# A change to a kernel

A Trainium2 kernel in raw Bass. Each change is traced through the code before it is run; then its result is given, and at the end why.

## The inputs

From the reference program:

~~~python
kernel_name = 'mk_conv_attn_hybrid_d2_conv_nchw256_r4_4fe627'
~~~

The reference program's inputs, by name, type and shape:

~~~text
x: float32 [4, 64, 16, 16]
L0_conv_wq: float32 [8, 64]
L0_conv_bq: float32 [8]
L0_conv_wk: float32 [8, 64]
L0_conv_bk: float32 [8]
L0_conv_wv: float32 [8, 64]
L0_conv_bv: float32 [8]
L0_conv_wo: float32 [64, 8]
L0_conv_bo: float32 [64]
L1_attn_Wcq: float32 [64, 24]
L1_attn_q_norm_w: float32 [24]
L1_attn_Wq_nope: float32 [24, 512]
L1_attn_Wq_rope: float32 [24, 256]
L1_attn_Wckv: float32 [64, 32]
L1_attn_kv_norm_w: float32 [32]
L1_attn_Wk_nope: float32 [32, 512]
L1_attn_Wv: float32 [32, 512]
L1_attn_Wk_rope: float32 [64, 16]
L1_attn_W_imp: float32 [64, 1]
L1_attn_Wsel_k: float32 [64, 768]
L1_attn_Wsel_v: float32 [64, 512]
L1_attn_Wwin_k: float32 [64, 768]
L1_attn_Wwin_v: float32 [64, 512]
L1_attn_Wgate: float32 [64, 3]
L1_attn_Wproj: float32 [512, 64]
L1_ffn_U_i: float32 [64, 64]
L1_ffn_V_i: float32 [64, 64]
L1_ffn_b_i: float32 [64]
L1_ffn_U_f: float32 [64, 64]
L1_ffn_V_f: float32 [64, 64]
L1_ffn_b_f: float32 [64]
L1_ffn_U_c: float32 [64, 64]
L1_ffn_V_c: float32 [64, 64]
L1_ffn_b_c: float32 [64]
L1_ffn_U_o: float32 [64, 64]
L1_ffn_V_o: float32 [64, 64]
L1_ffn_b_o: float32 [64]
~~~

## The kernel

This version passes the check below. Parts that the changes do not touch are left out, as marked.

~~~python
from contextlib import ExitStack
import concourse.bass as bass
from concourse import mybir
F32 = mybir.dt.float32
BF16 = mybir.dt.bfloat16
ALU = mybir.AluOpType
ACT = mybir.ActivationFunctionType
AX = mybir.AxisListType
NB, CH, T = 4, 64, 256
INNER = 8
NH, NOPE, ROPE, VD = 16, 32, 16, 32
HD = NOPE + ROPE
RQ, RKV = 24, 32
WINDOW, KEEP = 32, 128
NP = NH // 2
TB = T // 128
MAXROW, ROPEROW = 32, 48
NGRP = NH // 4
CQ, CKV, IMP, GATE = 0, RQ, RQ + RKV, RQ + RKV + 1
NCAT = GATE + 3
QROW, ONEROW, KROW = CH, CH + RQ, CH + 32
SCALE = float(HD) ** -0.5
FIRST = ("pair", "ident", "wqk", "bqk", "wv2", "wo9", "bv9")
STEPS = 8
QN = 64
NC = T // QN
NW = NC * NB
NG = NW * NP
START = 88
def conv_attn_lstm(nc, d, out):
    with ExitStack() as ctx:
        def sb(name, shape, dt=F32):
            return ctx.enter_context(nc.sbuf_tensor(name, shape, dt))
        def sem(name):
            return ctx.enter_context(nc.semaphore(name))
        K1 = [sb(f"K1{i}", [128, NB, NP, 128]) for i in range(TB)]
        KW = [sb(f"KW{i}", [128, NB, NP, 128]) for i in range(TB)]
        KS = sb("KS", [128, NB, NP, KEEP])
        QB = [sb(f"QB{i}", [128, NB, NP, 2 * QN]) for i in range(2)]
        V1 = [sb(f"V1{i}", [128, NB, NH * VD]) for i in range(TB)]
        VW = [sb(f"VW{i}", [128, NB, NH * VD]) for i in range(TB)]
        VS = sb("VS", [128, NB, NH * VD])
# ... lines 43 to 75 left out
        ident, ones = c["ident"], c["ones"]
        WX, WY, WK = (sb(n, [128, NP, 128]) for n in ("WX", "WY", "WK"))
        WV = sb("WV", [128, NH * VD])
        wsv = WK[0:CH, 0:4, :].rearrange("p g n -> p (g n)")
        krw = WK[0:CH, 4, :]
        CQT, SQT, KT = (sb(n, [128, T]) for n in ("CQT", "SQT", "KT"))
        ident16 = sb("ident16", [128, 128], BF16)
        masks16 = sb("masks16", [128, QN + 128], BF16)
        first16 = sb("first16", [128, 2 * QN], BF16)
# ... lines 85 to 95 left out
        csum = sb("csum", [128, NB * TB])
        crec = sb("crec", [128, NB * TB])
        x1 = sb("x1", [128, NB * TB, CH])
        x2 = sb("x2", [128, NB, CH])
        xn = tok[:, :, 0:CH]
        xm = sb("xm", [128, NB, CH])
        bn = sb("bn", [128, NB * TB, 6])
        mv = sb("mv", [128, NB * TB, 2])
        rstd = sb("rstd", [128, NB * TB])
        tokT = sb("tokT", [128, NB, T])
# ... lines 106 to 112 left out
        rank = sb("rank", [128, NB * TB])
        sel = sb("sel", [128, NB, TB])
        pos = sb("pos", [128, TB, NB])
        ra, rb = sb("ra", [128, 2, NB * QN]), sb("rb", [128, 2, NB * QN])
        krp = sb("krp", [128, NB, QN])
        nm, den, rec = (sb(n, [128, 4, 3]) for n in ("nm", "den", "rec"))
        E = sb("E", [128, 4, 512])
        xsT = E[0:CH, 0, :].rearrange("p (b n) -> p b n", b=NB)
        ET = sb("ET", [128, 2, 512])
        OT = sb("OT", [128, 2, NGRP * QN])
        xn2T = sb("xn2T", [CH + 1, T, NB])
        x2T = WY[0:CH].rearrange("p g n -> p (g n)").rearrange("p (b n) -> p b n", b=NB)
        hh = sb("hh", [128, 2 * STEPS, NB])
# ... lines 126 to 128 left out
        bank = [ctx.enter_context(nc.psum_tensor(f"bank{i}", [128, 512], F32)) for i in range(8)]
# ... lines 130 to 132 left out
        S = {n: sem(n) for n in names}
        block = ctx.enter_context(nc.Block())
        D = {"loads": 21 + 18}
        A_ = {"exp": 0, "cpt1": 9, "cpt3": 10, "gate": 11}
        E_BANK, P_BANK = (6, 7, 0, 1), (2, 3, 4, 5)
        S_BANK, T_BANK, O_BANK, LB, PJ = (0, 1, 5), 2, 3, 4, (6, 7)
        Y_AT = 256
        CELL = slice(64, 128)
        ALONE, OB = 192, 0
        def segments(ch):
            n = QN * (ch + 1)
            w = QN if ch == 0 else 128
            return [slice(0, n), slice(n, n + w), slice(n + w, n + w + KEEP)]
        def halves(ch):
            s = segments(ch)
            return [((0, 1), slice(0, s[1].stop)), ((2,), s[2])] if ch == 0 else \
                [((1, 2), slice(s[1].start, s[2].stop)), ((0,), s[0])]
        def blocks(ch):
            s = segments(ch)
            b = [(slice(128 * i, min(128 * i + 128, s[0].stop)), V1[i], min(128, s[0].stop - 128 * i))
                 for i in range(ch // 2 + 1)]
            b.append((s[1], VW[ch // 3], s[1].stop - s[1].start))
            b.append((s[2], VS, KEEP))
            return b
        uses = []
        def use(kind, i, ch, ring):
            at = ring[sum(u[3] in ring for u in uses) % len(ring)]
            uses.append((kind, i, ch, at))
        VALUES = ("V1", "VW", "VX", "VS", "X2T")
# ... lines 162 to 166 left out
        BEFORE = len(uses)
        plain = [[("Q", 0), ("kr", 0)], [("Q", 1), ("KW", 0)], [("K1", 0), ("Q", 2)], [("Q", 3), ("KW", 1)],
                 [("K1", 1), ("Q", 4)], [("Q", 5), ("KW", 2)], [("K1", 2), ("Q", 6)], [("Q", 7), ("KW", 3)],
                 [("K1", 3)]]
        mixed = [[("Q", 0), ("kr", 0)], [("Q", 1), ("KW", 0)], [("K1", 0), ("VW", 0)], [("Q", 2), ("VW", 1)],
                 [("Q", 3), ("KW", 1)], [("K1", 1), ("VW", 2)], [("Q", 4), ("VW", 3)], [("Q", 5), ("KW", 2)],
                 [("K1", 2), ("Q", 6)], [("Q", 7), ("KW", 3)], [("K1", 3), ("V1", 0)], [("V1", 1), ("V1", 2)],
                 [("V1", 3)]]
        M_AT, X_AT, SUM_AT, R_AT, T_AT, EV_AT, PV_AT = 2, 3, 5, 6, 10, 11, 12
        def due(h, later):
            g = (h - later) // 2
            return [g] if (h - later) % 2 == 0 and 0 <= g < NG else []
        def o_at(w):
            return 2 * (NP * w + NP - 1) + PV_AT + 1
        def tail_at(ch):
            return o_at(NB * ch + NB - 1) + 2
        issued, free_at = {}, 0
        waiting = [(ch, pair) for ch in (1, 2, 3) for pair in (mixed if ch == 2 else plain)]
        waiting = [(64 * ch - 62, [(kind, n, ch) for kind, n in pair], 4 if ch == 2 else 6) for ch, pair in waiting]
        waiting += [(16 * (NB + b) + 29, [("VX", b, 2)], 4) for b in range(NB)]
        waiting.sort(key=lambda u: u[0])
        for h in range(4 * 2 * NB * NP + START):
            asked = [(kind, ch, ch) for ch in range(NC) for kind, later in (("X2T", 1), ("XNT", 7))
                     if h == tail_at(ch) + later]
            near = [ch for ch in range(NC) for later in (1, 7) if 0 <= tail_at(ch) + later - h <= 2]
            if waiting and h % 2 == 1 and not near and h >= max(free_at, waiting[0][0]):
                _, asked, every = waiting.pop(0)
                free_at = h + every
            issued[h] = list(range(len(uses), len(uses) + len(asked)))
            for what in asked:
                use(*what, PJ)
        assert not waiting
        def taken_by(values, n):
            return sum((u[0] in VALUES) == values for u in uses[:n])
        def until(kind, ch):
            return max(n for n, u in enumerate(uses) if u[0] == kind and u[2] == ch) + 1
        def taken_in(h):
            return issued.get(h - 1, [])[:1] + issued.get(h - 2, [])[1:2]
        def at(g):
            w = g // NP
            return w // NB, w % NB, g % NP
        def rows(ch):
            return slice(QN * (ch % 2), QN * (ch % 2) + QN)
        def tokens(ch):
            return slice(QN * ch, QN * ch + QN)
        PE = {n: i + 1 for i, n in enumerate(
# ... lines 213 to 231 left out
        def _(pool):
# ... lines 233 to 268 left out
            def queries(n):
# ... lines 270 to 275 left out
                for i in range(2):
                    r = slice(64 * i, 64 * i + 64)
                    if i == 1:
                        pool.wait_ge(S["pq"], 2 * u + 1)
                    nc.gpsimd.tensor_tensor(
                        QB[ch % 2][r, :, p, QN * i:QN * i + QN], ra[r, u % 2, :].rearrange("p (b n) -> p b n", b=NB),
                        rb[r, u % 2, :].rearrange("p (b n) -> p b n", b=NB), ALU.add).then_inc(S["pq"], 1)
                pool.wait_ge(S["pq"], 2 * u + 2)
            def normalise(g):
                pool.wait_ge(S["rc"], g + 1)
# ... lines 286 to 313 left out
        def _(dve):
# ... lines 315 to 319 left out
            def after(value):
                dve.wait_ge(S["dve"], value)
            def link(ins):
                after(inc(ins))
# ... lines 324 to 328 left out
            def rsqrt_turn(y, x, n, r=slice(0, 128)):
                t = rtmp[r, 0:n]
                link(v.scalar_tensor_tensor(out=t, in0=y, scalar=-0.5, in1=y, op0=ALU.mult, op1=ALU.mult))
                link(v.tensor_tensor(t, t, x, ALU.mult))
                link(v.scalar_tensor_tensor(out=y, in0=t, scalar=1.5, in1=y, op0=ALU.add, op1=ALU.mult))
# ... lines 334 to 477 left out
            def halved(o, p):
                return o.rearrange("p (i b n) -> p i b n", i=p, b=NB)
            def project(n):
                kind, i, ch, at_bank = uses[n]
                o = bank[at_bank]
                dve.wait_ge(S["pj_ready"], n + 1)
                if kind == "KS":
                    v.tensor_tensor(KS[:, :, i, :], o[:, :].rearrange("p (b n) -> p b n", b=NB),
                                    KT[:, 0:KEEP].unsqueeze(1).broadcast_to([128, NB, KEEP]),
                                    ALU.mult).then_inc(S["pjd"], 1)
                    return
                if kind == "XNT":
                    v.tensor_copy(xn2T[0:CH, tokens(ch), :].rearrange("p t b -> p b t"),
                                  o[0:CH, 0:256].rearrange("p (b n) -> p b n", b=NB)).then_inc(S["pjd"], 1)
                    return
                here = slice(QN * (ch % 2), QN * (ch % 2) + QN)
                if kind == "kr":
                    v.tensor_tensor(krp[:, :, :], o[:, 0:NB * QN].rearrange("p (b n) -> p b n", b=NB),
                                    KT[:, tokens(ch)].unsqueeze(1).broadcast_to([128, NB, QN]),
                                    ALU.mult).then_inc(S["pjd"], 1)
                elif kind == "KW":
                    for j in range(2):
                        ins = v.tensor_tensor(KW[ch // 2][:, :, 2 * i + j, here], halved(o[:, :], 2)[:, j],
                                              KT[:, tokens(ch)].unsqueeze(1).broadcast_to([128, NB, QN]), ALU.mult)
                    ins.then_inc(S["pjd"], 1)
                elif kind == "K1":
                    if i == 0:
                        dve.wait_ge(S["pjd"], taken_by(False, n))
                    for j in range(2):
                        ins = v.tensor_tensor(K1[ch // 2][:, :, 2 * i + j, here], halved(o[:, :], 2)[:, j],
                                              krp[:, :, :], ALU.add)
                    ins.then_inc(S["pjd"], 1)
                else:
                    u = sum(w[0] == "Q" for w in uses[:n])
                    if u >= 2:
                        dve.wait_ge(S["pq"], 2 * u - 2)
                    for j, (t, table) in enumerate(((ra, CQT), (rb, SQT))):
                        ins = v.tensor_tensor(t[:, u % 2, :].rearrange("p (b n) -> p b n", b=NB), halved(o[:, :], 2)[:, j],
                                              table[:, tokens(ch)].unsqueeze(1).broadcast_to([128, NB, QN]), ALU.mult)
                    ins.then_inc(S["pjd"], 1)
            def maxima(g, part):
                ch = at(g)[0]
                if part == 0:
                    dve.wait_ge(S["s_ready"], g + 1)
                if ch == 1:
                    idx, cols = (0, 1, 2), slice(0, 384)
                else:
                    idx, cols = halves(ch)[part]
                if ch != 1 or part == 0:
                    ins = v.tensor_reduce(nm[:, g % 4, idx[0]:idx[-1] + 1],
                                          bank[S_BANK[g % 3]][:, cols].rearrange("p (s n) -> p s n", s=len(idx)),
                                          AX.X, ALU.max, negate=True)
                    if ch == 1 or part == 1:
                        ins.then_inc(S["mx"], 1)
            def sums(g):
                idx, cols = halves(at(g)[0])[0]
                dve.wait_ge(S["ex"], 2 * g + 1)
                v.tensor_reduce(den[:, g % 4, idx[0]:idx[-1] + 1],
                                E[:, g % 4, cols].rearrange("p (s n) -> p s n", s=2), AX.X, ALU.add
                                ).then_inc(S["dn"], 1)
            def reciprocals(g):
                dve.wait_ge(S["dn"], g + 1)
                dve.wait_ge(S["ex"], 2 * g + 2)
                v.reciprocal(rec[:, g % 4, :], den[:, g % 4, :]).then_inc(S["rc"], 1)
                ch = at(g)[0]
                if ch == 0:
                    dve.wait_ge(S["rc"], g + 1)
                    cols = segments(ch)[2]
                    v.tensor_scalar(E[:, g % 4, cols], E[:, g % 4, cols], rec[:, g % 4, 2:3], None,
                                    ALU.mult).then_inc(S["nv"], 1)
            def outputs(w):
                dve.wait_ge(S["pv"], NGRP * (w + 1))
                v.tensor_copy(OT[:, w % 2, :], bank[O_BANK][:, 0:Y_AT]).then_inc(S["od"], 1)
            def residual(w):
                ch, b = w // NB, w % NB
                r, a = rows(ch), TB * b + ch // 2
                dve.wait_ge(S["yr"], w + 1)
                v.tensor_tensor(x2[r, b, :], x1[r, a, :], bank[O_BANK][r, Y_AT:Y_AT + CH], ALU.add).then_inc(S["x2_done"], 1)
                dve.wait_ge(S["x2_done"], w + 1)
                link(v.bn_stats(bn[r, b, :], x2[r, b, :]))
                link(v.bn_aggr(mv[r, b, :], bn[r, b, :]))
            def tail(ch, step):
                r = rows(ch)
                if step == 0:
                    link(v.tensor_scalar(vare[r, 0:NB], mv[r, 0:NB, 1], 1e-5, None, ALU.add))
                    rsqrt_start(rstd[r, 0:NB], vare[r, 0:NB], NB, r)
                elif step <= 3:
                    rsqrt_turn(rstd[r, 0:NB], vare[r, 0:NB], NB, r)
                elif step <= 5:
                    for b in (0, 1) if step == 4 else (2, 3):
                        v.tensor_scalar(xm[r, b, :], x2[r, b, :], mv[r, b, 0:1], rstd[r, b:b + 1],
                                        ALU.subtract, ALU.mult).then_inc(S["ln_done"], 1)
            def step_start(t):
                prev = (t - 1) % (2 * STEPS)
                dve.wait_ge(S["h_ready"], t + 1)
                v.scalar_tensor_tensor(out=scan[:, 18:30:3], in0=hh[0:CH, prev, :], scalar=0.5,
                                       in1=bank[LB][CELL, 66:76:3], op0=ALU.mult,
                                       op1=ALU.mult).then_inc(S["hc_ready"], 1)
            def step_cell(t):
                dve.wait_ge(S["hc_ready"], t + 1)
                dve.wait_ge(S["t_gate"], t + 1)
                v.tensor_tensor_scan(bank[LB][CELL, 64:76], scan[:, 0:12], scan[:, 16:28], 0.0, ALU.mult,
                                     ALU.add).then_inc(S["c_new"], 1)
# ... lines 581 to 593 left out
            for h in range(START + T):
# ... lines 595 to 597 left out
                for part in range(2):
                    for g in due(h, M_AT + part):
                        maxima(g, part)
                for n in taken_in(h):
                    if uses[n][0] not in VALUES:
                        project(n)
                for w in range(NW):
# ... lines 605 to 607 left out
                        residual(w)
                if t >= 0:
                    step_cell(t)
                for g in due(h, SUM_AT):
                    sums(g)
                for g in due(h, R_AT):
                    reciprocals(g)
                for ch in range(NC):
                    if 1 <= h - tail_at(ch) <= 6:
                        tail(ch, h - tail_at(ch) - 1)
                if t >= 0:
                    step_end(t)
        @block.scalar
        def _(act):
# ... lines 622 to 655 left out
            def exponentials(g, part):
                ch = at(g)[0]
                act.wait_ge(S["mx"], g + 1)
                if part == 0 and g >= 4:
                    act.wait_ge(S["tr"], g - 3)
                for i in halves(ch)[part][0]:
                    cols = segments(ch)[i]
                    kept = {"accum_out": den[:, g % 4, i:i + 1]} if part == 1 else {}
                    ins = a_.activation(E[:, g % 4, cols], bank[S_BANK[g % 3]][:, cols], ACT.Exp,
                                        bias=nm[:, g % 4, i:i + 1], **kept)
                ins.then_inc(S["ex"], 1)
            def turned(g):
                cols = slice(0, 128 * len(blocks(at(g)[0])))
                act.wait_ge(S["tr"], g + 1)
                if g >= 2:
                    act.wait_ge(S["pv"], (g - 2) // 2 + 1)
                a_.activation(ET[:, g % 2, cols], bank[T_BANK][:, cols], ACT.Copy).then_inc(S["eva"], 1)
            def step_gates(t):
                act.wait_ge(S["g_in"], t + 1)
                n = 2 if t >= ALONE else 3
                o = 4 * n * (t % STEPS)
                a_.activation(scan[:, 2:2 + 14 * n].rearrange("p (g x) -> p g x", g=n)[:, :, 0:12:3],
                              bank[LB][0:CH, o:o + 4 * n].rearrange("p (g b) -> p g b", g=n),
                              ACT.Tanh).then_inc(S["t_gate"], 1)
                if t >= ALONE:
                    act.wait_ge(S["o_in"], t - ALONE + 1)
                    o = 4 * (t % STEPS)
                    a_.activation(scan[:, 30:42:3], bank[OB][0:CH, o:o + 4], ACT.Tanh)
            def step_cell(t):
                act.wait_ge(S["c_new"], t + 1)
                a_.activation(bank[LB][CELL, 80:84], bank[LB][CELL, 66:76:3], ACT.Tanh,
                              scale=0.5).then_inc(S["t_cell"], 1)
# ... lines 688 to 690 left out
            for h in range(START + T):
                t = h - START
                if t >= 0:
                    step_gates(t)
                for g in due(h, EV_AT):
                    turned(g)
                if t >= 0:
                    step_cell(t)
                for part in range(2):
# ... lines 700 to 705 left out
        def _(pe):
            mm, tr = nc.tensor.matmul, nc.tensor.transpose
            def part(out, lhsT, rhs, start):
                return mm(out, lhsT, rhs, start=start, stop=True, skip_group_check=True)
            def done(name, ins):
                ins.then_inc(S["pe"], 1)
                order.append(name)
                assert len(order) == PE[name], name
# ... lines 714 to 798 left out
            for a in range(8):
                n = part(bank[3][0:CH, KEEP * (a // 2):KEEP * (a // 2) + KEEP], xn[:, a, :], diag[:, a, :], a == 0)
            done("selT", n)
            def project(n):
                kind, i, ch, at_bank = uses[n]
                o = bank[at_bank]
                same = [m for m in range(n) if uses[m][3] == at_bank]
                if same:
                    values = uses[same[-1]][0] in VALUES
                    pe.wait_ge(S["pja" if values else "pjd"], taken_by(values, same[-1] + 1))
                low, high = slice(0, CH), slice(CH, 128)
                here = slice(128 * (ch // 2), 128 * (ch // 2) + 128)
                if kind in ("X2T", "XNT"):
                    r = rows(ch)
                    if kind == "XNT":
                        pe.wait_ge(S["ln_done"], NB * (ch + 1))
                    else:
                        pe.wait_ge(S["x2_done"], NB * (ch + 1))
                    for b in range(NB):
                        last = tr(o[0:CH, QN * b:QN * b + QN], xm[r, b, :] if kind == "XNT" else x2[r, b, :], ident[r, r])
                elif kind == "kr":
                    last = part(o[:, 0:NB * QN], krw, tokT[low, :, tokens(ch)], True)
                elif kind == "Q":
                    for j, w in enumerate((WX, WY)):
                        last = part(o[:, 256 * j:256 * j + 256], w[high, i, :], tokT[high, :, tokens(ch)], j == 0)
                elif kind == "KW":
                    for j in range(2):
                        last = part(o[:, 256 * j:256 * j + 256], WX[low, 2 * i + j, :], tokT[low, :, tokens(ch)], j == 0)
                elif kind == "K1":
                    for j in range(2):
                        last = part(o[:, 256 * j:256 * j + 256], WK[high, 2 * i + j, :], tokT[high, :, tokens(ch)], j == 0)
                elif kind == "KS":
                    last = part(o[:, :], WY[low, i, :], xsT[:, :, :], True)
                elif kind == "V1":
                    last = part(o[:, :], tokT[high, i, here], WV[high, :], True)
                elif kind == "VW":
                    last = part(o[:, :], tokT[low, i, here], WV[low, :], True)
                elif kind == "VX":
                    last = part(o[:, :], tokT[low, i, QN:QN + 128], WV[low, :], True)
                else:
                    last = part(o[:, :], xsT[:, i, :], wsv, True)
                last.then_inc(S["pj_ready"], 1)
            def scores(g, half):
                ch, b, p = at(g)
                o, (s1, sw, ss) = bank[S_BANK[g % 3]], segments(ch)
                q = QB[ch % 2][:, b, p, :]
                if half == 0:
                    if p == 0 and b == 0:
                        pe.wait_ge(S["pjd"], taken_by(False, until("K1", ch) if ch else BEFORE))
                        pe.wait_ge(S["pq"], 2 * NP * (ch + 1))
                    if g == 2:
                        pe.wait_ge(S["pja"], taken_by(True, BEFORE))
                    if g >= 3:
                        pe.wait_ge(S["ex"], 2 * g - 4)
                    mask = first16 if ch == 0 else masks16
                    part(o[:, s1.stop - QN:sw.stop], ident16[:, :], mask[:, :], True)
                    if ch == 2:
                        part(o[:, sw.start:sw.start + QN], q, KW[0][:, b, p, QN:], False)
                        part(o[:, sw.start + QN:sw.stop], q, KW[1][:, b, p, 0:QN], False)
                    else:
                        part(o[:, sw], q, KW[ch // 2][:, b, p, 0:sw.stop - sw.start], False)
                    part(o[:, ss], q, KS[:, b, p, :], False)
                else:
                    first = min(s1.stop, 128)
                    last = part(o[:, 0:first], q, K1[0][:, b, p, 0:first], False)
                    if s1.stop > 128:
                        last = part(o[:, 128:s1.stop], q, K1[1][:, b, p, 0:s1.stop - 128], False)
                    last.then_inc(S["s_ready"], 1)
            def transposes(g):
                ch = at(g)[0]
                pe.wait_ge(S["nz"], g + 1)
                if ch == 0:
                    pe.wait_ge(S["nv"], g + 1)
                if g >= 1:
                    pe.wait_ge(S["eva"], g)
                for i, (cols, _, n) in enumerate(blocks(ch)):
                    last = tr(bank[T_BANK][0:n, 128 * i:128 * i + 128], E[:, g % 4, cols], ident[:, :])
                last.then_inc(S["tr"], 1)
            def outputs(q):
                g = 2 * q
                ch, b, p = at(g)
                w = g // NP
                pe.wait_ge(S["eva"], g + 2)
                if ch == 2 and p == 0:
                    pe.wait_ge(S["pja"], taken_by(True, [u[:2] for u in uses].index(("VX", b)) + 1))
                if g == 0:
                    pe.wait_ge(S["pja"], taken_by(True, BEFORE))
                if p == 0:
                    pe.wait_ge(S["x2_done"], w)
                cols = slice(QN * (p // 2), QN * (p // 2) + QN)
                for i, (_, val, n) in enumerate(blocks(ch)):
                    for j in range(4):
                        at_ = 128 * i + QN * (j % 2)
                        head = 2 * p + j
                        last = part(bank[O_BANK][32 * j:32 * j + 32, cols], val[0:n, b, VD * head:VD * head + VD],
                                    ET[0:n, j // 2, at_:at_ + QN], i == 0 and p == 0)
                last.then_inc(S["pv"], 1)
            def project_out(w):
                pe.wait_ge(S["od"], w + 1)
                for i in range(NGRP):
                    last = part(bank[O_BANK][rows(w // NB), Y_AT:Y_AT + CH], OT[:, w % 2, QN * i:QN * i + QN],
                                c["wproj"][:, i, :], i == 0)
                last.then_inc(S["yr"], 1)
            def gate_inputs(o, k, gates):
                n = len(gates)
                for i, g in enumerate(gates):
                    part(o[0:CH, 0:4 * n * STEPS].rearrange("p (t g b) -> p t g b", g=n, b=NB)[:, :, i, :],
                         u_half[:, g, :], xn2T[:, k * STEPS:k * STEPS + STEPS, :], i == 0)
# ... lines 907 to 919 left out
            def next_inputs(t):
                if t >= 1:
                    pe.wait_ge(S["t_gate"], t)
                if t % QN == 0:
                    pe.wait_ge(S["pjd"], taken_by(False, until("XNT", t // QN)))
                gate_inputs(bank[LB], t // STEPS, (0, 1) if t >= ALONE else (0, 1, 2))
            pe.wait_ge(S["tok_ready"], 1)
            pe.wait_ge(S["xs_ready"], 1)
            pe.wait_ge(S["pool_c"], D["weights"])
            for n in range(BEFORE):
                project(n)
            for h in range(START + T):
                t = h - START
                if t >= 0:
                    step(t)
                for g in due(h, PV_AT):
                    if g % 2 == 1:
                        outputs(g // 2)
                for i in range(2):
                    for g in due(h, i):
                        scores(g, i)
                for g in due(h, T_AT):
                    transposes(g)
                for w in range(NW):
                    if o_at(w) + 1 == h:
                        project_out(w)
                for n in issued.get(h, ()):
                    project(n)
                if t >= -1 and (t + 1) % STEPS == 0 and t + 1 < T:
                    next_inputs(t + 1)
def _host(inputs):
# ... lines 951 to 981 left out
    kr = heads(KROW, None, np.repeat(i["L1_attn_Wk_rope"][:, None], NH, 1), 0)
    a["wkr"] = np.ascontiguousarray(kr[:, :, 0, :].transpose(1, 0, 2))
    for n, src, one in (("ww", "Wwin_k", 2), ("ws", "Wsel_k", 1)):
# ... lines 985 to 1005 left out
    low = f(-1e30)
# ... lines 1007 to 1015 left out
def kernel(**inputs):
# ... lines 1017 to 1020 left out
    d = {k: nc.dram_tensor(k + "_dram", v.shape, mybir.dt.from_np(v.dtype), kind="ExternalInput").ap()
         for k, v in arrays.items()}
    out = nc.dram_tensor("out_dram", (NB, CH, T), F32, kind="ExternalOutput").ap()
# ... lines 1024 to 1027 left out
~~~

## The check

Each version is built for the chip and then run in the instruction-level simulator with its race detector on. The run must end, and the outputs must be finite and agree with the reference within bounds. A version can fail by a data race, a semaphore race, a deadlock, NaN or inf, wrong values, a read of memory that it has not written, or a refusal by the build. The simulator fills memory that was never written with NaN and refuses most reads of bytes that still belong to an earlier tile.

## Change 1, to the kernel above

~~~diff
--- before.py
+++ after.py
@@ -26,7 +26,8 @@
 NC = T // QN
 NW = NC * NB
 NG = NW * NP
-START = 88
+START = 85
+STREAM, ALONE_STREAM = 3600, 1536
 def conv_attn_lstm(nc, d, out):
     with ExitStack() as ctx:
         def sb(name, shape, dt=F32):
@@ -78,7 +79,8 @@
         WV = sb("WV", [128, NH * VD])
         wsv = WK[0:CH, 0:4, :].rearrange("p g n -> p (g n)")
         krw = WK[0:CH, 4, :]
-        CQT, SQT, KT = (sb(n, [128, T]) for n in ("CQT", "SQT", "KT"))
+        CST, KT = sb("CST", [128, 2, T]), sb("KT", [128, T])
+        CQT, SQT = CST[:, 0, :], CST[:, 1, :]
         ident16 = sb("ident16", [128, 128], BF16)
         masks16 = sb("masks16", [128, QN + 128], BF16)
         first16 = sb("first16", [128, 2 * QN], BF16)
@@ -96,7 +98,6 @@
         csum = sb("csum", [128, NB * TB])
         crec = sb("crec", [128, NB * TB])
         x1 = sb("x1", [128, NB * TB, CH])
-        x2 = sb("x2", [128, NB, CH])
         xn = tok[:, :, 0:CH]
         xm = sb("xm", [128, NB, CH])
         bn = sb("bn", [128, NB * TB, 6])
@@ -113,13 +114,13 @@
         rank = sb("rank", [128, NB * TB])
         sel = sb("sel", [128, NB, TB])
         pos = sb("pos", [128, TB, NB])
-        ra, rb = sb("ra", [128, 2, NB * QN]), sb("rb", [128, 2, NB * QN])
+        rab = sb("rab", [128, 2, 2, NB * QN])
         krp = sb("krp", [128, NB, QN])
         nm, den, rec = (sb(n, [128, 4, 3]) for n in ("nm", "den", "rec"))
         E = sb("E", [128, 4, 512])
         xsT = E[0:CH, 0, :].rearrange("p (b n) -> p b n", b=NB)
-        ET = sb("ET", [128, 2, 512])
-        OT = sb("OT", [128, 2, NGRP * QN])
+        ET = sb("ET", [128, 3, 512])
+        OT = sb("OT", [128, NGRP * QN])
         xn2T = sb("xn2T", [CH + 1, T, NB])
         x2T = WY[0:CH].rearrange("p g n -> p (g n)").rearrange("p (b n) -> p b n", b=NB)
         hh = sb("hh", [128, 2 * STEPS, NB])
@@ -138,7 +139,7 @@
         S_BANK, T_BANK, O_BANK, LB, PJ = (0, 1, 5), 2, 3, 4, (6, 7)
         Y_AT = 256
         CELL = slice(64, 128)
-        ALONE, OB = 192, 0
+        ALONE, OB = 184, 0
         def segments(ch):
             n = QN * (ch + 1)
             w = QN if ch == 0 else 128
@@ -147,6 +148,11 @@
             s = segments(ch)
             return [((0, 1), slice(0, s[1].stop)), ((2,), s[2])] if ch == 0 else \
                 [((1, 2), slice(s[1].start, s[2].stop)), ((0,), s[0])]
+        def summed(ch):
+            s = segments(ch)
+            return ((2,), s[2]) if ch >= 2 else halves(ch)[0]
+        def sum_at(ch):
+            return 4 if ch >= 2 else 5
         def blocks(ch):
             s = segments(ch)
             b = [(slice(128 * i, min(128 * i + 128, s[0].stop)), V1[i], min(128, s[0].stop - 128 * i))
@@ -168,11 +174,11 @@
         plain = [[("Q", 0), ("kr", 0)], [("Q", 1), ("KW", 0)], [("K1", 0), ("Q", 2)], [("Q", 3), ("KW", 1)],
                  [("K1", 1), ("Q", 4)], [("Q", 5), ("KW", 2)], [("K1", 2), ("Q", 6)], [("Q", 7), ("KW", 3)],
                  [("K1", 3)]]
-        mixed = [[("Q", 0), ("kr", 0)], [("Q", 1), ("KW", 0)], [("K1", 0), ("VW", 0)], [("Q", 2), ("VW", 1)],
-                 [("Q", 3), ("KW", 1)], [("K1", 1), ("VW", 2)], [("Q", 4), ("VW", 3)], [("Q", 5), ("KW", 2)],
-                 [("K1", 2), ("Q", 6)], [("Q", 7), ("KW", 3)], [("K1", 3), ("V1", 0)], [("V1", 1), ("V1", 2)],
-                 [("V1", 3)]]
-        M_AT, X_AT, SUM_AT, R_AT, T_AT, EV_AT, PV_AT = 2, 3, 5, 6, 10, 11, 12
+        mixed = [[("Q", 0), ("kr", 0)], [("Q", 1), ("VW", 0)], [("KW", 0), ("V1", 0)], [("Q", 2), ("VW", 1)],
+                 [("KW", 1), ("V1", 1)], [("Q", 3), ("VW", 2)], [("KW", 2), ("V1", 2)], [("Q", 4), ("VW", 3)],
+                 [("KW", 3), ("V1", 3)], [("Q", 5), ("K1", 0)], [("Q", 6), ("K1", 1)], [("Q", 7), ("K1", 2)],
+                 [("K1", 3)]]
+        M_AT, X_AT, R_AT, T_AT, EV_AT, PV_AT = 2, 3, 5, 9, 10, 12
         def due(h, later):
             g = (h - later) // 2
             return [g] if (h - later) % 2 == 0 and 0 <= g < NG else []
@@ -180,31 +186,65 @@
             return 2 * (NP * w + NP - 1) + PV_AT + 1
         def tail_at(ch):
             return o_at(NB * ch + NB - 1) + 2
-        issued, free_at = {}, 0
+        X2T_AT = 1
+        def xnt_at(ch):
+            return 3 if ch == 0 else 7
+        issued, taken, free_at = {}, {}, 0
         waiting = [(ch, pair) for ch in (1, 2, 3) for pair in (mixed if ch == 2 else plain)]
-        waiting = [(64 * ch - 62, [(kind, n, ch) for kind, n in pair], 4 if ch == 2 else 6) for ch, pair in waiting]
+        waiting = [(64 * ch - 63, [(kind, n, ch) for kind, n in pair], 4 if ch == 2 else 6) for ch, pair in waiting]
         waiting += [(16 * (NB + b) + 29, [("VX", b, 2)], 4) for b in range(NB)]
         waiting.sort(key=lambda u: u[0])
-        for h in range(4 * 2 * NB * NP + START):
-            asked = [(kind, ch, ch) for ch in range(NC) for kind, later in (("X2T", 1), ("XNT", 7))
-                     if h == tail_at(ch) + later]
-            near = [ch for ch in range(NC) for later in (1, 7) if 0 <= tail_at(ch) + later - h <= 2]
-            if waiting and h % 2 == 1 and not near and h >= max(free_at, waiting[0][0]):
+        TAILS = {tail_at(ch) + later: (kind, ch, ch) for ch in range(NC)
+                 for kind, later in (("X2T", X2T_AT), ("XNT", xnt_at(ch)))}
+        for h in range(2 * NG + START):
+            asked, parts, every = [], [(h, None)], 0
+            if h in TAILS:
+                asked = [TAILS[h]]
+            elif (waiting and h % 2 == 1 and h >= max(free_at, waiting[0][0])
+                  and not any(x in TAILS for x in range(h - 1, h + 5))):
                 _, asked, every = waiting.pop(0)
+                parts = [(h, 0), (h + 2, 1)]
                 free_at = h + every
-            issued[h] = list(range(len(uses), len(uses) + len(asked)))
-            for what in asked:
+            first = len(uses)
+            for n, what in enumerate(asked):
                 use(*what, PJ)
+                late = n == 1 and every == 6
+                taken.setdefault(parts[-1][0] + 1 + late, []).append(first + n)
+            for when, part in parts:
+                issued.setdefault(when, []).extend((first + n, part) for n in range(len(asked)))
         assert not waiting
         def taken_by(values, n):
             return sum((u[0] in VALUES) == values for u in uses[:n])
         def until(kind, ch):
             return max(n for n, u in enumerate(uses) if u[0] == kind and u[2] == ch) + 1
         def taken_in(h):
-            return issued.get(h - 1, [])[:1] + issued.get(h - 2, [])[1:2]
+            return taken.get(h, [])
         def at(g):
             w = g // NP
             return w // NB, w % NB, g % NP
+        def streamed(h):
+            n = 0
+            for g in due(h, 0):
+                s = segments(at(g)[0])
+                n += QN + s[1].stop - s[0].stop + 4 * (s[2].stop - s[0].stop)
+            for g in due(h, 1):
+                n += 4 * segments(at(g)[0])[0].stop
+            for g in due(h, T_AT):
+                n += 256 * len(blocks(at(g)[0]))
+            for g in due(h, PV_AT):
+                n += g % 2 * 256 * len(blocks(at(g)[0]))
+            n += 512 * len(issued.get(h, ()))
+            return n
+        def idle_columns(h):
+            if h <= START:
+                return 0
+            if h < 2 * NG:
+                want = STREAM - streamed(h) - streamed(h + 1)
+            elif h - START < ALONE:
+                want = STREAM // 2 - streamed(h)
+            else:
+                want = ALONE_STREAM
+            return 64 * min(max(want // 64, 0), 24)
         def rows(ch):
             return slice(QN * (ch % 2), QN * (ch % 2) + QN)
         def tokens(ch):
@@ -278,8 +318,8 @@
                     if i == 1:
                         pool.wait_ge(S["pq"], 2 * u + 1)
                     nc.gpsimd.tensor_tensor(
-                        QB[ch % 2][r, :, p, QN * i:QN * i + QN], ra[r, u % 2, :].rearrange("p (b n) -> p b n", b=NB),
-                        rb[r, u % 2, :].rearrange("p (b n) -> p b n", b=NB), ALU.add).then_inc(S["pq"], 1)
+                        QB[ch % 2][r, :, p, QN * i:QN * i + QN], rab[r, u % 2, 0, :].rearrange("p (b n) -> p b n", b=NB),
+                        rab[r, u % 2, 1, :].rearrange("p (b n) -> p b n", b=NB), ALU.add).then_inc(S["pq"], 1)
                 pool.wait_ge(S["pq"], 2 * u + 2)
             def normalise(g):
                 pool.wait_ge(S["rc"], g + 1)
@@ -496,25 +536,24 @@
                                     KT[:, tokens(ch)].unsqueeze(1).broadcast_to([128, NB, QN]),
                                     ALU.mult).then_inc(S["pjd"], 1)
                 elif kind == "KW":
-                    for j in range(2):
-                        ins = v.tensor_tensor(KW[ch // 2][:, :, 2 * i + j, here], halved(o[:, :], 2)[:, j],
-                                              KT[:, tokens(ch)].unsqueeze(1).broadcast_to([128, NB, QN]), ALU.mult)
-                    ins.then_inc(S["pjd"], 1)
+                    v.tensor_tensor(KW[ch // 2][:, :, 2 * i:2 * i + 2, here].rearrange("p b j n -> p j b n"),
+                                    halved(o[:, :], 2),
+                                    KT[:, tokens(ch)].unsqueeze(1).unsqueeze(1).broadcast_to([128, 2, NB, QN]),
+                                    ALU.mult).then_inc(S["pjd"], 1)
                 elif kind == "K1":
                     if i == 0:
                         dve.wait_ge(S["pjd"], taken_by(False, n))
-                    for j in range(2):
-                        ins = v.tensor_tensor(K1[ch // 2][:, :, 2 * i + j, here], halved(o[:, :], 2)[:, j],
-                                              krp[:, :, :], ALU.add)
-                    ins.then_inc(S["pjd"], 1)
+                    v.tensor_tensor(K1[ch // 2][:, :, 2 * i:2 * i + 2, here].rearrange("p b j n -> p j b n"),
+                                    halved(o[:, :], 2),
+                                    krp[:, :, :].unsqueeze(1).broadcast_to([128, 2, NB, QN]),
+                                    ALU.add).then_inc(S["pjd"], 1)
                 else:
                     u = sum(w[0] == "Q" for w in uses[:n])
                     if u >= 2:
                         dve.wait_ge(S["pq"], 2 * u - 2)
-                    for j, (t, table) in enumerate(((ra, CQT), (rb, SQT))):
-                        ins = v.tensor_tensor(t[:, u % 2, :].rearrange("p (b n) -> p b n", b=NB), halved(o[:, :], 2)[:, j],
-                                              table[:, tokens(ch)].unsqueeze(1).broadcast_to([128, NB, QN]), ALU.mult)
-                    ins.then_inc(S["pjd"], 1)
+                    v.tensor_tensor(rab[:, u % 2, :, :].rearrange("p i (b n) -> p i b n", b=NB), halved(o[:, :], 2),
+                                    CST[:, :, tokens(ch)].unsqueeze(2).broadcast_to([128, 2, NB, QN]),
+                                    ALU.mult).then_inc(S["pjd"], 1)
             def maxima(g, part):
                 ch = at(g)[0]
                 if part == 0:
@@ -530,10 +569,10 @@
                     if ch == 1 or part == 1:
                         ins.then_inc(S["mx"], 1)
             def sums(g):
-                idx, cols = halves(at(g)[0])[0]
+                idx, cols = summed(at(g)[0])
                 dve.wait_ge(S["ex"], 2 * g + 1)
                 v.tensor_reduce(den[:, g % 4, idx[0]:idx[-1] + 1],
-                                E[:, g % 4, cols].rearrange("p (s n) -> p s n", s=2), AX.X, ALU.add
+                                E[:, g % 4, cols].rearrange("p (s n) -> p s n", s=len(idx)), AX.X, ALU.add
                                 ).then_inc(S["dn"], 1)
             def reciprocals(g):
                 dve.wait_ge(S["dn"], g + 1)
@@ -547,14 +586,14 @@
                                     ALU.mult).then_inc(S["nv"], 1)
             def outputs(w):
                 dve.wait_ge(S["pv"], NGRP * (w + 1))
-                v.tensor_copy(OT[:, w % 2, :], bank[O_BANK][:, 0:Y_AT]).then_inc(S["od"], 1)
+                v.tensor_copy(OT[:, :], bank[O_BANK][:, 0:Y_AT]).then_inc(S["od"], 1)
             def residual(w):
                 ch, b = w // NB, w % NB
                 r, a = rows(ch), TB * b + ch // 2
                 dve.wait_ge(S["yr"], w + 1)
-                v.tensor_tensor(x2[r, b, :], x1[r, a, :], bank[O_BANK][r, Y_AT:Y_AT + CH], ALU.add).then_inc(S["x2_done"], 1)
+                v.tensor_tensor(x1[r, a, :], x1[r, a, :], bank[O_BANK][r, Y_AT:Y_AT + CH], ALU.add).then_inc(S["x2_done"], 1)
                 dve.wait_ge(S["x2_done"], w + 1)
-                link(v.bn_stats(bn[r, b, :], x2[r, b, :]))
+                link(v.bn_stats(bn[r, b, :], x1[r, a, :]))
                 link(v.bn_aggr(mv[r, b, :], bn[r, b, :]))
             def tail(ch, step):
                 r = rows(ch)
@@ -565,7 +604,7 @@
                     rsqrt_turn(rstd[r, 0:NB], vare[r, 0:NB], NB, r)
                 elif step <= 5:
                     for b in (0, 1) if step == 4 else (2, 3):
-                        v.tensor_scalar(xm[r, b, :], x2[r, b, :], mv[r, b, 0:1], rstd[r, b:b + 1],
+                        v.tensor_scalar(xm[r, b, :], x1[r, TB * b + ch // 2, :], mv[r, b, 0:1], rstd[r, b:b + 1],
                                         ALU.subtract, ALU.mult).then_inc(S["ln_done"], 1)
             def step_start(t):
                 prev = (t - 1) % (2 * STEPS)
@@ -598,6 +637,12 @@
                 for part in range(2):
                     for g in due(h, M_AT + part):
                         maxima(g, part)
+                for later in (4, 5):
+                    for g in due(h, later):
+                        if sum_at(at(g)[0]) == later:
+                            sums(g)
+                for g in due(h, R_AT):
+                    reciprocals(g)
                 for n in taken_in(h):
                     if uses[n][0] not in VALUES:
                         project(n)
@@ -608,13 +653,10 @@
                         residual(w)
                 if t >= 0:
                     step_cell(t)
-                for g in due(h, SUM_AT):
-                    sums(g)
-                for g in due(h, R_AT):
-                    reciprocals(g)
                 for ch in range(NC):
-                    if 1 <= h - tail_at(ch) <= 6:
-                        tail(ch, h - tail_at(ch) - 1)
+                    for n in range(6):
+                        if h - tail_at(ch) == (1 + n // 4 if ch == 0 else 1 + n):
+                            tail(ch, n)
                 if t >= 0:
                     step_end(t)
         @block.scalar
@@ -660,16 +702,17 @@
                     act.wait_ge(S["tr"], g - 3)
                 for i in halves(ch)[part][0]:
                     cols = segments(ch)[i]
-                    kept = {"accum_out": den[:, g % 4, i:i + 1]} if part == 1 else {}
+                    kept = {} if i in summed(ch)[0] else {"accum_out": den[:, g % 4, i:i + 1]}
                     ins = a_.activation(E[:, g % 4, cols], bank[S_BANK[g % 3]][:, cols], ACT.Exp,
                                         bias=nm[:, g % 4, i:i + 1], **kept)
                 ins.then_inc(S["ex"], 1)
-            def turned(g):
-                cols = slice(0, 128 * len(blocks(at(g)[0])))
-                act.wait_ge(S["tr"], g + 1)
-                if g >= 2:
-                    act.wait_ge(S["pv"], (g - 2) // 2 + 1)
-                a_.activation(ET[:, g % 2, cols], bank[T_BANK][:, cols], ACT.Copy).then_inc(S["eva"], 1)
+            def turned(g, part):
+                cols = slice(256 * part, min(256 * part + 256, 128 * len(blocks(at(g)[0]))))
+                if part == 0:
+                    act.wait_ge(S["tr"], g + 1)
+                    if g >= 3:
+                        act.wait_ge(S["pv"], (g - 3) // 2 + 1)
+                a_.activation(ET[:, g % 3, cols], bank[T_BANK][:, cols], ACT.Copy).then_inc(S["eva"], 1)
             def step_gates(t):
                 act.wait_ge(S["g_in"], t + 1)
                 n = 2 if t >= ALONE else 3
@@ -692,8 +735,9 @@
                 t = h - START
                 if t >= 0:
                     step_gates(t)
-                for g in due(h, EV_AT):
-                    turned(g)
+                for part in range(2):
+                    for g in due(h, EV_AT + part):
+                        turned(g, part)
                 if t >= 0:
                     step_cell(t)
                 for part in range(2):
@@ -799,15 +843,16 @@
             for a in range(8):
                 n = part(bank[3][0:CH, KEEP * (a // 2):KEEP * (a // 2) + KEEP], xn[:, a, :], diag[:, a, :], a == 0)
             done("selT", n)
-            def project(n):
+            def project(n, which):
                 kind, i, ch, at_bank = uses[n]
                 o = bank[at_bank]
                 same = [m for m in range(n) if uses[m][3] == at_bank]
-                if same:
+                if same and which != 1:
                     values = uses[same[-1]][0] in VALUES
                     pe.wait_ge(S["pja" if values else "pjd"], taken_by(values, same[-1] + 1))
                 low, high = slice(0, CH), slice(CH, 128)
                 here = slice(128 * (ch // 2), 128 * (ch // 2) + 128)
+                last = None
                 if kind in ("X2T", "XNT"):
                     r = rows(ch)
                     if kind == "XNT":
@@ -815,29 +860,39 @@
                     else:
                         pe.wait_ge(S["x2_done"], NB * (ch + 1))
                     for b in range(NB):
-                        last = tr(o[0:CH, QN * b:QN * b + QN], xm[r, b, :] if kind == "XNT" else x2[r, b, :], ident[r, r])
+                        src = xm[r, b, :] if kind == "XNT" else x1[r, TB * b + ch // 2, :]
+                        last = tr(o[0:CH, QN * b:QN * b + QN], src, ident[r, r])
                 elif kind == "kr":
-                    last = part(o[:, 0:NB * QN], krw, tokT[low, :, tokens(ch)], True)
-                elif kind == "Q":
-                    for j, w in enumerate((WX, WY)):
-                        last = part(o[:, 256 * j:256 * j + 256], w[high, i, :], tokT[high, :, tokens(ch)], j == 0)
-                elif kind == "KW":
-                    for j in range(2):
-                        last = part(o[:, 256 * j:256 * j + 256], WX[low, 2 * i + j, :], tokT[low, :, tokens(ch)], j == 0)
-                elif kind == "K1":
-                    for j in range(2):
-                        last = part(o[:, 256 * j:256 * j + 256], WK[high, 2 * i + j, :], tokT[high, :, tokens(ch)], j == 0)
+                    if which != 1:
+                        part(o[:, 0:128], krw, tokT[low, 0:2, tokens(ch)], True)
+                    if which != 0:
+                        last = part(o[:, 128:256], krw, tokT[low, 2:4, tokens(ch)], False)
+                elif kind in ("V1", "VW", "VX", "VS"):
+                    if kind == "V1":
+                        src, w = tokT[high, i, here], WV[high, :]
+                    elif kind == "VS":
+                        src, w = xsT[:, i, :], wsv
+                    else:
+                        src, w = tokT[low, i, here if kind == "VW" else slice(QN, QN + 128)], WV[low, :]
+                    if which != 1:
+                        part(o[:, 0:256], src, w[:, 0:256], True)
+                    if which != 0:
+                        last = part(o[:, 256:512], src, w[:, 256:512], False)
                 elif kind == "KS":
                     last = part(o[:, :], WY[low, i, :], xsT[:, :, :], True)
-                elif kind == "V1":
-                    last = part(o[:, :], tokT[high, i, here], WV[high, :], True)
-                elif kind == "VW":
-                    last = part(o[:, :], tokT[low, i, here], WV[low, :], True)
-                elif kind == "VX":
-                    last = part(o[:, :], tokT[low, i, QN:QN + 128], WV[low, :], True)
                 else:
-                    last = part(o[:, :], xsT[:, i, :], wsv, True)
-                last.then_inc(S["pj_ready"], 1)
+                    for j in range(2):
+                        if which == 1 - j:
+                            continue
+                        if kind == "Q":
+                            w, src = (WX, WY)[j][high, i, :], tokT[high, :, tokens(ch)]
+                        elif kind == "KW":
+                            w, src = WX[low, 2 * i + j, :], tokT[low, :, tokens(ch)]
+                        else:
+                            w, src = WK[high, 2 * i + j, :], tokT[high, :, tokens(ch)]
+                        last = part(o[:, 256 * j:256 * j + 256], w, src, j == 0)
+                if which != 0:
+                    last.then_inc(S["pj_ready"], 1)
             def scores(g, half):
                 ch, b, p = at(g)
                 o, (s1, sw, ss) = bank[S_BANK[g % 3]], segments(ch)
@@ -850,6 +905,7 @@
                         pe.wait_ge(S["pja"], taken_by(True, BEFORE))
                     if g >= 3:
                         pe.wait_ge(S["ex"], 2 * g - 4)
+                    idle(o, idle_columns(2 * g))
                     mask = first16 if ch == 0 else masks16
                     part(o[:, s1.stop - QN:sw.stop], ident16[:, :], mask[:, :], True)
                     if ch == 2:
@@ -864,13 +920,18 @@
                     if s1.stop > 128:
                         last = part(o[:, 128:s1.stop], q, K1[1][:, b, p, 0:s1.stop - 128], False)
                     last.then_inc(S["s_ready"], 1)
+            def idle(o, n):
+                for at_ in range(0, n, 512):
+                    m = min(512, n - at_)
+                    mm(o[:, 0:m], ident16[:, :], ident16[:, 0:64].unsqueeze(1).broadcast_to([128, m // 64, 64]),
+                       start=True, stop=True)
             def transposes(g):
                 ch = at(g)[0]
                 pe.wait_ge(S["nz"], g + 1)
                 if ch == 0:
                     pe.wait_ge(S["nv"], g + 1)
                 if g >= 1:
-                    pe.wait_ge(S["eva"], g)
+                    pe.wait_ge(S["eva"], 2 * g)
                 for i, (cols, _, n) in enumerate(blocks(ch)):
                     last = tr(bank[T_BANK][0:n, 128 * i:128 * i + 128], E[:, g % 4, cols], ident[:, :])
                 last.then_inc(S["tr"], 1)
@@ -878,7 +939,7 @@
                 g = 2 * q
                 ch, b, p = at(g)
                 w = g // NP
-                pe.wait_ge(S["eva"], g + 2)
+                pe.wait_ge(S["eva"], 2 * g + 4)
                 if ch == 2 and p == 0:
                     pe.wait_ge(S["pja"], taken_by(True, [u[:2] for u in uses].index(("VX", b)) + 1))
                 if g == 0:
@@ -891,12 +952,12 @@
                         at_ = 128 * i + QN * (j % 2)
                         head = 2 * p + j
                         last = part(bank[O_BANK][32 * j:32 * j + 32, cols], val[0:n, b, VD * head:VD * head + VD],
-                                    ET[0:n, j // 2, at_:at_ + QN], i == 0 and p == 0)
+                                    ET[0:n, (g + j // 2) % 3, at_:at_ + QN], i == 0 and p == 0)
                 last.then_inc(S["pv"], 1)
             def project_out(w):
                 pe.wait_ge(S["od"], w + 1)
                 for i in range(NGRP):
-                    last = part(bank[O_BANK][rows(w // NB), Y_AT:Y_AT + CH], OT[:, w % 2, QN * i:QN * i + QN],
+                    last = part(bank[O_BANK][rows(w // NB), Y_AT:Y_AT + CH], OT[:, QN * i:QN * i + QN],
                                 c["wproj"][:, i, :], i == 0)
                 last.then_inc(S["yr"], 1)
             def gate_inputs(o, k, gates):
@@ -927,24 +988,28 @@
             pe.wait_ge(S["xs_ready"], 1)
             pe.wait_ge(S["pool_c"], D["weights"])
             for n in range(BEFORE):
-                project(n)
+                project(n, None)
             for h in range(START + T):
                 t = h - START
                 if t >= 0:
                     step(t)
+                for i in range(2):
+                    for g in due(h, i):
+                        scores(g, i)
                 for g in due(h, PV_AT):
                     if g % 2 == 1:
                         outputs(g // 2)
-                for i in range(2):
-                    for g in due(h, i):
-                        scores(g, i)
+                for n, which in issued.get(h, ()):
+                    project(n, which)
                 for g in due(h, T_AT):
                     transposes(g)
                 for w in range(NW):
                     if o_at(w) + 1 == h:
                         project_out(w)
-                for n in issued.get(h, ()):
-                    project(n)
+                if h >= 2 * NG and t < T - 1:
+                    if h == 2 * NG:
+                        pe.wait_ge(S["ex"], 2 * NG - 4)
+                    idle(bank[S_BANK[(NG - 3) % 3]], idle_columns(h))
                 if t >= -1 and (t + 1) % STEPS == 0 and t + 1 < T:
                     next_inputs(t + 1)
 def _host(inputs):
~~~

### Trace

1. Hunks in order.
- Constants: `START` 88 to 85; `STREAM` and `ALONE_STREAM` added.
- `CQT`, `SQT` become views of `CST`; `ra`, `rb` become `rab`; `x2` goes and `x1` is updated in place; `ET` gets three slots, `OT` one; `ALONE` 184.
- `summed`, `sum_at`: which den columns DVE sums, and when.
- `mixed` reordered; `R_AT` 5, `T_AT` 9, `EV_AT` 10; `SUM_AT` removed.
- Issue schedule: start `64 * ch - 63`, split parts, `TAILS` guard, `taken`; `streamed` and `idle_columns` added.
- Pool reads `rab`; DVE `project` uses one instruction per use; `sums`, `reciprocals` move earlier; the ch 0 tail is faster.
- ACT: `accum_out` choice, `turned` in two parts (`eva` twice per g).
- PE: `project(n, which)`, `idle`, `eva` waits doubled, `ET` modulo 3, `scores` before `outputs`, `project` before `transposes`.

2. Storage. `CST` has the bytes of `CQT` plus `SQT`, `rab` those of `ra` plus `rb`. `ET` grows by 2 KiB per partition, while `OT` shrinks by 1 KiB and `x2` frees 1 KiB. Growth is zero. Loads of `CQT` and `SQT` are in omitted lines, but both names remain as views of `CST`.

3. Is the single `OT` overwritten too early? `outputs(w)` on DVE waits `S["pv"], NGRP * (w + 1)`. The PE matmuls behind that count follow `project_out(w-1)`, and PE `outputs` at p == 0 waits `x2_done` >= w, which follows `yr` >= w. The Trainium skill's TensorE page also states that matmuls complete in program order. This closes.

4. `x1` in place: `residual(w)` writes `x1[r, TB*b + ch//2, :]`. For ch 0 and 1 the slot is shared, but `rows(ch)` differ (0:64, 64:128). ch 2 and 3 use the other slot. `bn_stats` waits `x2_done` w+1. Each row half has one writer per chunk.

5. `eva`. Blocks: ch 0 and 1 give 3, ch 2 and 3 give 4, so part 1 is 256:384 or 256:512, never empty. `transposes(g)` waits 2g, both parts of g-1. `outputs` waits 2g+4, both parts of g+1. For g=3, `ET` slot 0 is reused after `pv` >= 1, the pair (0, 1). For g=64, `pv` >= 31 covers pair 30, g 60 and 61, and 61 is the slot's earlier owner. Both close.

6. `den`. For ch 2, `summed` is index 2, so ACT accumulates 1 (part 0) and 0 (part 1), and DVE sums 2 with `s=len(idx)` = 1. Part 0 waits `tr` >= g-3, after `transposes(g-4)`, hence after `nz` and the reciprocal of g-4. `reciprocals` at 2g+5 waits `dn` g+1 and `ex` 2g+2. All three columns are written.

7. DVE operands: `KW[...][:, :, 2i:2i+2, here]` as [128, 2, 4, 64] has partition dim 0 and three free dims; `halved` and the broadcast match it. One PSUM input only. Legal on what is printed.

8. Now the schedule, run by hand. PV_AT=12, so `o_at(3)` = 62+13 = 75 and `tail_at(0)` = 77. The others are 141, 205, 269. `TAILS`: 78 and 80 (ch 0), 142 and 148 (ch 1), 206 and 212, 270 and 276. A pair may start at odd h only if none lies in h-1..h+4.
ch 1, key 1, spacing 6: 1, 7, ..., 49. The last, `K1` 3, has parts at 49 and 51. Scores of ch 1 begin at h=64. Safe.

9. ch 2, key 65, spacing 4, 13 pairs: 65, 69, 73. At 77 the window 76..81 holds 78; 79 and 81 also fail (80). Next is 83, then 87, 91, 95, 99, 103, 107, 111, 115, 119. `K1` 3 has parts at 119 and 121; scores of ch 2 begin at 128. Safe, and `free_at` is 123.

10. What comes next in the sorted list? `VX` keys `16 * (NB + b) + 29` are 93, 109, 125, 141; ch 3's nine pairs have key 129. So the order is VX0, VX1, VX2, nine ch 3 pairs, VX3. VX0 at 123, VX1 at 127, VX2 at 131, `free_at` 135.
ch 3 pair 1 at 135 (134..139 clear), `free_at` 141. h=141 and 143 see 142; 145, 147 and 149 see 148. Pair 2 goes at 151 (150..155). Then 157, 163, 169, 175, 181, 187, 193. So pair 9, `("K1", 3)`, starts at h=193 with its second part at 195, and VX3 starts at h=199.

11. Is that late for its readers? PE `outputs(44)`: g=88, ch = 88//8//4 = 2, b=3, p=0. It runs when `due(h, PV_AT)` yields 89, at h=2*89+12 = 190. It executes `pe.wait_ge(S["pja"], taken_by(True, [u[:2] for u in uses].index(("VX", b)) + 1))`, a count that includes VX3 itself.
`pja` for VX3 comes only after `pj_ready` from the PE's `project` part 1 of VX3, put in the queue at h=201. The wait at h=190 stands before it on the same engine. The increment cannot come.

12. Check of the count: could `pja` reach it from another value? `taken_by(True, n+1)` counts every VALUES use up to and including VX3. Uses issued later on PE cannot supply more either, since all sit behind the wait. The ACT consumer is omitted in part, yet whatever it does needs the matmul that writes VX3.

13. Does the same model agree with the earlier version? There, keys 66 and 130 and the looser `near` rule give ch 2 at 67, 71, 75, 79, 85, ..., 117, VX0..2 at 121, 125, 129, ch 3 at 133, 139, 145, ..., 181, and VX3 at 187. That is before 190 and `K1` before 192, so the passing schedule fits narrowly. The new guard of h-1..h+4 costs ch 3 ten slots between 141 and 151.

14. A second instance: `scores(96, 0)` at h=192 waits `pjd` for `until("K1", 3)`, but that use is projected at h=193 and 195. It blocks too, had h=190 been passed.

15. `idle` matmuls before h=190: they start at h above 85, write `bank[S_BANK[g % 3]]` after `ex` 2g-4, so the earlier reader g-3 is finished; the mask matmul with start follows and overwrites. `ident16` is BF16 on both sides. The split projections set start only in part 0, and part 1 writes other columns of the same bank. No earlier fault shows.

16. Forecast: the issue list, a pure Python calculation on printed lines, places VX3's matmuls behind the PE wait that needs them. This holds on every schedule: PE stops at h=190, the other engines drain up to their own waits, and the kernel hangs. No race was found ahead of it.

Verdict before the run: it deadlocks (chance of passing: 4 in 100).

### Result

The version deadlocked.

~~~text
DeadlockException: Deadlock detected!
simulate(): machine quiescent with 23 timeline(s) still parked — deadlock:
  core 0 I-3076: parked on SemWait { wait: SyncWait { sync_type: semaphore, id: 131, ant_name: Some("t_gate"), wait_mode: sem_ge_imm, wait_value: Some(107), wait_reg: None }, receive_overhead_ns: 7 }
  core 0 I-5955: parked on SemWait { wait: SyncWait { sync_type: semaphore, id: 129, ant_name: Some("g_in"), wait_mode: sem_ge_imm, wait_value: Some(107), wait_reg: None }, receive_overhead_ns: 8 }
  core 0 I-709: parked on SemWait { wait: SyncWait { sync_type: semaphore, id: 117, ant_name: Some("rc"), wait_mode: sem_ge_imm, wait_value: Some(95), wait_reg: None }, receive_overhead_ns: 35 }
[cut]
~~~

## Trying a fix

Steps 10, 11 and 14 found it. `g_in` and `t_gate` parked at 107 and `rc` at 95 fit a PE stopped at h=190; its own line is cut. `VX` 3 must start by 187, `K1` 3 before 192. Spacing 4 for ch 3 supplies both and keeps the `TAILS` guard.

~~~diff
--- before.py
+++ after.py
@@ -192,5 +192,5 @@
         issued, taken, free_at = {}, {}, 0
         waiting = [(ch, pair) for ch in (1, 2, 3) for pair in (mixed if ch == 2 else plain)]
-        waiting = [(64 * ch - 63, [(kind, n, ch) for kind, n in pair], 4 if ch == 2 else 6) for ch, pair in waiting]
+        waiting = [(64 * ch - 63, [(kind, n, ch) for kind, n in pair], 4 if ch >= 2 else 6) for ch, pair in waiting]
         waiting += [(16 * (NB + b) + 29, [("VX", b, 2)], 4) for b in range(NB)]
         waiting.sort(key=lambda u: u[0])
~~~

The ch 3 pairs now start at 135, then 151, 155, up to 179, and `VX` 3 starts at 183 with its second part at 185. Both deadlines are met. `late` is false for these pairs, so DVE takes both uses at h+3, before PE needs the banks at h+4, as in ch 2. Storage is unchanged. The risk is a fault after h=190 that the hang hid, likely around `ALONE` 184 in left-out lines. Chance of passing: 82 in 100.

The patched version passed the check.

The pass confirms that closer chunk 3 pairs cure the fault; no chip run was made. It does not test the two deadlines apart. The patch gives up the spacing of 6, and `late` with it, for chunk 3 only; the change's other parts stay. "`K1` 3 before 192" is true of its second part: starts are odd, so 189 is the last that serves. Sorting `VX` 3 ahead of those pairs would not be enough on its own: at spacing 6, `K1` 3 starts at 193 even with `VX` 3 behind it, past 189, and putting `VX` 3 first cannot make it earlier.

## Why change 1 failed

The rule comes from the code: on one engine, a wait must not stand ahead of the only work that can lead to its count. Before the change, chunk 3's pairs ran six apart too, but the looser `near` rule let them start at 139 and 145, and each use was issued whole, so `VX` 3 came at 187. A chip would hang too; the Trainium skill's page on debugging hangs names unsatisfiable semaphore waits (not run).

The trace in hindsight. The forecast was right. Steps 10 and 11 decided it, and the recount gives the same issue list. Step 13 holds: the first kernel issued `K1` 3 at 181, ahead of 192. Step 14's second blockage was real but masked; the patched version lacks it, with `K1` 3 ending at 181 and `VX` 3 at 185. Step 12 rested on partly omitted ACT code, though any consumer needs `VX` 3's matmuls first. The deadlock alone did not prove steps 3 to 7 and 15; the later pass, with those lines unchanged, found no fault in them under the check.

To carry over. When a change alters when queued work may be issued, run the whole issue list by hand and compare each item's last half with the first wait for it on the same engine, above all for items that a sort puts last.
